# A change to a kernel

A Trainium2 kernel in raw Bass. Each change is traced through the code before it is run; then its result is given, and at the end why.

## The inputs

From the reference program:

~~~python
kernel_name = 'mk_flamingo_gated_d2_seqx_r4_8d3de0'
~~~

The reference program's inputs, by name, type and shape:

~~~text
x: float32 [16, 256, 256]
ctx_1024: float32 [16, 256, 256]
g_xattn: float32 [2]
g_ffn: float32 [2]
L0_xattn_Wq: float32 [256, 256]
L0_xattn_Wk: float32 [256, 256]
L0_xattn_Wv: float32 [256, 256]
L0_ffn_gate_w: float32 [32, 256]
L0_ffn_e_bias: float32 [32]
L0_ffn_up_w: float32 [32, 128, 256]
L0_ffn_down_w: float32 [32, 256, 128]
L0_ffn_shared_up_w: float32 [512, 256]
L0_ffn_shared_down_w: float32 [256, 512]
L1_xattn_wq: float32 [256, 256]
L1_xattn_bq: float32 [256]
L1_xattn_wk: float32 [256, 256]
L1_xattn_bk: float32 [256]
L1_xattn_wv: float32 [256, 256]
L1_xattn_bv: float32 [256]
L1_xattn_wo: float32 [256, 256]
L1_xattn_bo: float32 [256]
L1_ffn_W_fc: float32 [1024, 256]
L1_ffn_W_proj: float32 [256, 1024]
~~~

## The kernel

This version passes the check below. Parts that the changes do not touch are left out, as marked.

~~~python
from contextlib import ExitStack
import numpy as np
import concourse.bass as bass
from concourse import mybir
F32 = mybir.dt.float32
F16 = mybir.dt.float16
ALU = mybir.AluOpType
ACT = mybir.ActivationFunctionType
AX_X = mybir.AxisListType.X
P = 128
NB, SEQ, D = 16, 256, 256
DT = D // P
PAIR = 2
T = PAIR * SEQ
TT = T // P
GROUPS = NB // PAIR
EXPERTS, SHARED = 32, 4
CHUNKS = EXPERTS + SHARED
FC = 8
TOP_GROUPS, TOP_K = 4, 6
EXPERT_GROUPS = 8
ROUTED_SCALE = 2.5
HEADS, HD = 16, 16
STEPS, BETA, THRESHOLD = 5, 0.9, 1.0
EPS = 1e-5
SX = 16.0
SW = 256.0
SR = 8.0
SV = 16.0
SM = 16.0
SF = 1.0 / 16.0
BIG = 1.0e30
WEIGHTS = {}
def pack(part, sizes):
    at = 0
    for name, n in sizes:
        WEIGHTS[name] = (part, at, n)
        at += n
    return at
STAGES = 3
_cols = (pack(0, (("wq0", DT * D), ("wk0", DT * D), ("wv0", DT * D), ("gate", DT * EXPERTS),
# ... lines 42 to 44 left out
ROUNDS = (7, 2)
STAGE = tuple(-(-c // (r * STAGES)) for c, r in zip(_cols, ROUNDS))
WCOLS = tuple(n * r * STAGES for n, r in zip(STAGE, ROUNDS))
CONSTS = {}
CCOLS = 0
# ... lines 50 to 53 left out
HEAD = 4
class Signal:
    def __init__(self, sem, events):
        self.sem = sem
        self.events = list(events)
    def at(self, g, event):
        return HEAD + g * len(self.events) + self.events.index(event) + 1
def wait(eng, sem, value):
    if not isinstance(value, int) or value > 0:
        eng.wait_ge(sem, value)
class Banks:
    def __init__(self, banks, full, read, steps):
        self.banks, self.full, self.read, self.steps = banks, full, read, list(steps)
    def bank(self, step):
        return self.banks[self.steps.index(step) % len(self.banks)]
    def reader(self, step):
        return self.read[self.steps.index(step) % len(self.banks)]
    def full_at(self, g, step):
        return g * len(self.steps) + self.steps.index(step) + 1
    def read_at(self, g, step, done=1):
        k, n = self.steps.index(step), len(self.banks)
        return HEAD + g * len(range(k % n, len(self.steps), n)) + k // n + done
    def wait_free(self, eng, g, step):
        wait(eng, self.reader(step), self.read_at(g, step, 0))
    def wait_full(self, eng, g, step):
        eng.wait_ge(self.full, self.full_at(g, step))
    def wait_read(self, eng, g, step):
        eng.wait_ge(self.reader(step), self.read_at(g, step))
def constants():
    c = np.zeros((P, CCOLS), np.float32)
    def put(name, a):
        o, n = CONSTS[name]
        c[:a.shape[0], o:o + n] = a.reshape(a.shape[0], n)
# ... lines 87 to 101 left out
    den = np.zeros((P, P))
    den[32 * (np.arange(P) // 32) + HD, np.arange(P)] = 1
    put("den", den)
    pick = np.zeros((P, EXPERTS))
    pick[np.arange(64), np.arange(64) % 32] = 1
    put("pick", pick)
    return c
def build(nc, x, ctx, gates, weights0, weights1, consts, ebias, bqk, bv, bo, x_mid, den_mid, out):
    with ExitStack() as whole:
        sem = lambda name: whole.enter_context(nc.semaphore(name))
        psum = [whole.enter_context(nc.psum_tensor(f"bank{b}", [P, 512], F32)) for b in range(8)]
        def sb(name, shape, dt=F32, to=whole):
            return to.enter_context(nc.sbuf_tensor(name, shape, dt))
# ... lines 115 to 125 left out
        def const(name):
            o, n = CONSTS[name]
            return table[:, o:o + n]
        ident = const("ident")
        layer0 = whole.enter_context(ExitStack())
        w0_hi, w0_lo = (sb(f"w0_{n}", [P, WCOLS[0]], F16, layer0) for n in ("hi", "lo"))
        w_hi, w_lo = (w0_hi, w1_hi), (w0_lo, w1_lo)
        def weight(part, name, start, n):
            layer, at, _ = WEIGHTS[name]
            return part[layer][:, at + start:at + start + n]
        loaded = [sem(f"weights_loaded{i}") for i in range(STAGES)]
        consts_in = sem("consts_in")
# ... lines 138 to 141 left out
        with ExitStack() as first:
# ... lines 143 to 146 left out
            def _(sp):
                for t, src in ((table[:, :], consts), (bias_qk[:, :], bqk),
                               (bias_e[:, :], ebias.partition_broadcast(P)),
                               (bias_v[:, :], bv.partition_broadcast(P)),
                               (bias_o[:, :], bo.partition_broadcast(P)),
                               (gate_in[:, :], gates.partition_broadcast(P))):
                    sp.dma_start(t, src).then_inc(consts_in, 16)
                for s in range(STAGES):
                    sp.dma_start(stage[:, s, 0:STAGE[0]], weights0[:, s * STAGE[0]:(s + 1) * STAGE[0]]) \
                      .then_inc(loaded[s], 16)
                for k, src, before, rounds in packs:
                    n = STAGE[k]
                    with sp.Fori(1 if k == 0 else 0, rounds) as i:
                        for s in range(STAGES):
                            sp.wait_ge(split, (i + before) * STAGES + s - STAGES + 1)
                            sp.dma_start(stage[:, s, 0:n], src[:, bass.ds(i * (STAGES * n) + s * n, n)]) \
                              .then_inc(loaded[s], 16)
            @block.scalar
            def _(act):
                act.wait_ge(consts_in, 6 * 16)
                nc.scalar.activation(tanh_g[:, :], gate_in[:, :], ACT.Tanh).then_inc(tanh_done, 1)
                for k, _, before, rounds in packs:
                    n = STAGE[k]
                    with act.Fori(0, rounds) as i:
                        for s in range(STAGES):
                            act.wait_ge(loaded[s], (i + before) * 16 + 16)
                            nc.scalar.activation(w_hi[k][:, bass.ds(i * (STAGES * n) + s * n, n)], stage[:, s, 0:n],
                                                 ACT.Copy, scale=SW).then_inc(rounded, 1)
            @block.vector
            def _(dve):
                nc.vector.memset(minus_half[:, :], -0.5).then_inc(setup_done, 1)
                dve.wait_ge(consts_in, 6 * 16)
                nc.vector.tensor_copy(pick16[:, :], const("pick")).then_inc(setup_done, 1)
                dve.wait_ge(tanh_done, 1)
                for k, undo in enumerate((1 / SV, 1 / SW, 1.0, 1 / STEPS)):
                    nc.vector.tensor_scalar(step_of[:, k:k + 1], tanh_g[:, k:k + 1], undo, None, ALU.mult) \
                      .then_inc(setup_done, 1)
                for k, _, before, rounds in packs:
                    n = STAGE[k]
                    with dve.Fori(0, rounds) as i:
                        for s in range(STAGES):
                            dve.wait_ge(rounded, (i + before) * STAGES + s + 1)
                            cols = bass.ds(i * (STAGES * n) + s * n, n)
                            nc.vector.scalar_tensor_tensor(out=w_lo[k][:, cols], in0=stage[:, s, 0:n], scalar=SW,
                                                           in1=w_hi[k][:, cols], op0=ALU.mult, op1=ALU.subtract) \
                              .then_inc(split, 1)
        def parts3(a_hi, a_lo, b_hi, b_lo):
            return ((a_hi, b_hi), (a_hi, b_lo), (a_lo, b_hi))
        def product(pe, dst, pairs):
            todo = [ab for a_hi, a_lo, b_hi, b_lo in pairs for ab in parts3(a_hi, a_lo, b_hi, b_lo)]
            for n, (a, b) in enumerate(todo):
                mm = pe.matmul(dst, a, b, start=n == 0, stop=n == len(todo) - 1)
            return mm
        def run(main, *sides):
            never = 1000
            slots = [next(side, never) for side in sides]
            def until(now):
                for n, side in enumerate(sides):
                    while slots[n] <= now:
                        slots[n] = next(side, never)
            for now, _ in enumerate(main):
                until(now)
            until(never - 1)
        def transposes(pe, bank, src, dt):
            for tt in range(TT):
                mm = pe.transpose(bank[:, tt * P:(tt + 1) * P], src[:, tt, dt * P:(dt + 1) * P], ident)
            return mm
        with ExitStack() as first:
            x_tok = [sb(f"x_tok{p}", [P, TT, D], to=first) for p in range(2)]
# ... lines 216 to 254 left out
            FILL = {"ctx0": 0, "ctx1": 0, "k0": 2, "k1": 3, "v0": 4, "v1": 5, "x0": 7, "x1": 7, "q0": 9, "q1": 10,
# ... lines 256 to 267 left out
            combined = Signal(sem("a_combined"), [0])
            preset = sem("a_preset")
            waited = sem("a_waited")
            up_done = Signal(sem("a_up_done"), range(CHUNKS))
# ... lines 272 to 279 left out
            def previous(sig, g, k):
                return HEAD + g * len(sig.events) + k + 1
            block = first.enter_context(nc.Block())
            def attend_sp(sp, i, j):
                p = j
                wait(sp, x_out[p], 16 * i)
                sp.dma_start(x_tok[p][:, :, :], x[2 * i + j]).then_inc(x_in[p], 16)
                g = 2 * i + j
                if not isinstance(g, int) or g > 0:
                    ring.wait_full(sp, g - 1, "ctx1")
                sp.dma_start(ctx_tok[:, :, :], ctx[2 * i + j]).then_inc(ctx_in, 16)
            def attend_pe(pe, i, j):
                p, g = j, 2 * i + j
                def fill(step):
                    ring.wait_free(pe, g, step)
                    return ring.bank(step)
                def project(s, a_hi, a_lo, src):
                    for m in range(2):
                        yield FILL[f"{s}{m}"]
                        b = fill(f"{s}{m}")
                        for dt in range(DT):
                            ring.wait_read(pe, g, f"{src}{dt}")
                        product(pe, b[:, :], [(weight(w_hi, f"w{s}0", dt * D + m * P, P),
                                               weight(w_lo, f"w{s}0", dt * D + m * P, P),
                                               a_hi[:, dt, :], a_lo[:, dt, :]) for dt in range(DT)]) \
                            .then_inc(ring.full, 1)
# ... lines 306 to 374 left out
                def high(step, hi, scale):
                    yield FILL[step]
                    ring.wait_full(act, g, step)
                    nc.scalar.activation(hi, ring.bank(step)[:, :], ACT.Copy, scale=scale).then_inc(hi_done.sem, 1)
                def high_turned(s):
                    act.wait_ge(turned.sem, turned.at(g, s))
                    nc.scalar.activation(rot_hi[s][:, :, :], rot[s][:, 0:2, :], ACT.Copy).then_inc(hi_done.sem, 1)
# ... lines 382 to 405 left out
            def moments_of(dve, sig, src):
                for tt in range(TT):
                    nc.vector.bn_stats(stats[:, tt, :], src[:, tt, :])
                dve.drain()
                for tt in range(TT):
                    nc.vector.bn_aggr(moments[:, tt, :], stats[:, tt, :])
                dve.drain()
                nc.vector.tensor_scalar(var_eps[:, :], moments[:, :, 1], EPS, None, ALU.add).then_inc(sig.sem, 1)
            def normalise(dve, sig, k, rs, g, src):
                dve.wait_ge(rs.sem, rs.at(g, f"{k}"))
                for tt in range(TT):
                    ins = nc.vector.tensor_scalar(xn[:, tt, :], src[:, tt, :], moments[:, tt, 0:1], rstd[:, tt:tt + 1],
                                                  ALU.subtract, ALU.mult)
                ins.then_inc(sig.sem, 1)
            def low_of_bank(dve, rg, sig, g, step, key, hi, lo, scale, cols=slice(None), rows=slice(None)):
                dve.wait_ge(sig.sem, sig.at(g, key))
                nc.vector.scalar_tensor_tensor(out=lo, in0=rg.bank(step)[rows, cols], scalar=scale, in1=hi,
                                               op0=ALU.mult, op1=ALU.subtract).then_inc(rg.reader(step), 1)
            def attend_dve(dve, i, j):
                p, g = j, 2 * i + j
                def low(step, hi, lo, scale):
                    yield FILL[step]
                    low_of_bank(dve, ring, hi_done, g, step, step, hi, lo, scale)
                def turn(s):
                    cos = const(f"c{s}").unsqueeze(1).to_broadcast([P, PAIR, SEQ])
                    sin = const(f"s{s}").unsqueeze(1).to_broadcast([P, PAIR, SEQ])
                    for m, (fa, fb) in enumerate(((cos, sin), (sin, cos))):
                        yield FILL[f"{s}{m}"]
                        ring.wait_full(dve, g, f"{s}{m}")
                        src = ring.bank(f"{s}{m}")[:, :].rearrange("p (b t) -> p b t", b=PAIR)
                        for n, f in enumerate((fa, fb)):
                            ins = nc.vector.tensor_tensor(
                                rot[s][:, 2 * m + n, :].rearrange("p (b t) -> p b t", b=PAIR), src, f, ALU.mult)
                        ins.then_inc(ring.reader(f"{s}{m}"), 1)
                def values(n):
                    yield from low(f"v{n}", v_hi[:, 2 * n:2 * n + 2, :].rearrange("p t d -> p (t d)"),
                                   v_lo[:, 2 * n:2 * n + 2, :].rearrange("p t d -> p (t d)"), SV / (SX * SW))
# ... lines 443 to 491 left out
            def low_of_turned(dve, g, s):
                dve.wait_ge(hi_done.sem, hi_done.at(g, s))
                nc.vector.tensor_tensor(rot_lo[s][:, :, :], rot[s][:, 0:2, :], rot_hi[s][:, :, :], ALU.subtract) \
                  .then_inc(lo_done.sem, 1)
            def router(dve, g):
                V = nc.vector
                def done(ins):
                    dve.drain()
                yield
# ... lines 501 to 516 left out
                for tt in range(TT):
                    ins = V.max(top8[:, tt, :], g_pad[:, tt, :])
                done(ins)
                for tt in range(TT):
                    ins = V.match_replace(g_out[:, tt, :], top8[:, tt, :], g_pad[:, tt, :], -BIG)
                done(ins)
                yield
                done(V.tensor_scalar(g_mask[:, :, :], g_out[:, :, 0:EXPERT_GROUPS], -BIG, None, ALU.is_equal))
                for tt in range(TT):
                    ins = V.tensor_tensor(e_pad[:, tt, 0:EXPERTS].rearrange("p (g f) -> p g f", f=4),
                                          biased[:, tt, :].rearrange("p (g f) -> p g f", f=4),
                                          g_mask[:, tt, :].unsqueeze(2).to_broadcast([P, EXPERT_GROUPS, 4]), ALU.mult)
                done(ins)
                yield
                for tt in range(TT):
                    ins = V.max(top8[:, tt, :], e_pad[:, tt, :])
                done(ins)
                for tt in range(TT):
                    ins = V.match_replace(e_out[:, tt, :], top8[:, tt, :], e_pad[:, tt, :], -BIG)
                done(ins)
                yield
                done(V.scalar_tensor_tensor(out=chosen[:, :, :], in0=e_out[:, :, 0:EXPERTS], scalar=-BIG,
# ... lines 539 to 545 left out
            def attend_pool(pool, i, j):
                g = 2 * i + j
                def power(k):
                    pool.wait_ge(norm.sem, norm.at(g, f"var{k}"))
                    nc.gpsimd.tensor_tensor(rstd[:, :], var_eps[:, :], minus_half[:, :], ALU.pow) \
                      .then_inc(rsqrt.sem, 1)
                def turn(s):
                    for m in range(2):
                        ring.wait_read(pool, g, f"{s}{m}")
                    nc.gpsimd.tensor_tensor(rot[s][:, 0, :], rot[s][:, 0, :], rot[s][:, 2, :], ALU.subtract)
                    nc.gpsimd.tensor_tensor(rot[s][:, 1, :], rot[s][:, 1, :], rot[s][:, 3, :], ALU.add) \
                      .then_inc(turned.sem, 1)
                yield FILL["k1"] + 1
# ... lines 559 to 567 left out
                def up(e):
                    wait(pe, relu_done.sem, previous(relu_done, g, e - 2))
                    product(pe, hbank[e % 2][:, :],
                            [(weight(w_hi, "up", (e * DT + dt) * P, P), weight(w_lo, "up", (e * DT + dt) * P, P),
                              xf_hi[p][:, dt, :], xf_lo[p][:, dt, :]) for dt in range(DT)]).then_inc(up_done.sem, 1)
                def spread(e):
                    wait(pe, gated_done.sem, previous(gated_done, g, e - 1))
                    pe.matmul(cbank[:, :], pick16[0:96, e:e + 1].to_broadcast([96, P]), comb_t[p][:, :],
                              start=True, stop=True).then_inc(cb_done.sem, 1)
# ... lines 577 to 634 left out
            def experts_pool(pool, i, j):
                g = 2 * i + j
                for e in range(CHUNKS):
                    if e < EXPERTS:
                        pool.wait_ge(gated_done.sem, gated_done.at(g, e))
                    else:
                        pool.wait_ge(relu_done.sem, relu_done.at(g, e))
                    wait(pool, hid_lo_done.sem, previous(hid_lo_done, g, e - 3))
                    by = gated if e < EXPERTS else relu
                    nc.gpsimd.tensor_tensor(hid[:, e % 3, :], relu[:, e % 2, :], by[:, e % 2, :], ALU.mult) \
                      .then_inc(hid_done.sem, 1)
                    yield
            def experts_sp(sp, i, j):
                g = 2 * i + j
                sp.wait_ge(x_done.sem, x_done.at(g, 1))
                sp.dma_start(x_mid[g], x_tok[j][:, :, :]).then_inc(x_out[j], 16)
            def both(eng, attend, experts):
                for _ in attend(eng, 0, 0):
                    pass
                with eng.Fori(0, GROUPS // 2 - 1) as i:
                    for j in range(2):
                        run(experts(eng, i, j), attend(eng, i + j, 1 - j))
                last = GROUPS // 2 - 1
                run(experts(eng, last, 0), attend(eng, last, 1))
                run(experts(eng, last, 1), iter(()))
            @block.sync
            def _(sp):
                attend_sp(sp, 0, 0)
                attend_sp(sp, 0, 1)
                with sp.Fori(0, GROUPS // 2 - 1) as i:
                    for j in range(2):
                        experts_sp(sp, i, j)
                        attend_sp(sp, i + 1, j)
                for j in range(2):
                    experts_sp(sp, GROUPS // 2 - 1, j)
                for j in range(2):
                    sp.wait_ge(x_out[j], 16 * (GROUPS // 2))
            @block.tensor
            def _(pe):
                pe.wait_ge(preset, 1)
                both(pe, attend_pe, experts_pe)
            @block.scalar
            def _(act):
                both(act, attend_act, experts_act)
            @block.vector
            def _(dve):
                for p in range(2):
                    nc.vector.memset(comb_t[p][64:96, :], 0.0)
                nc.vector.memset(g_pad[:, :, EXPERT_GROUPS:], BIG)
                nc.vector.memset(e_pad[:, :, EXPERTS:], BIG).then_inc(preset, 1)
                dve.wait_ge(preset, 1)
                both(dve, attend_dve, experts_dve)
            @block.gpsimd
            def _(pool):
                for s in (norm, rsqrt, hi_done, lo_done, turned, combined, up_done, relu_done, cb_done, gated_done,
                          hid_done, hid_hi_done, hid_lo_done, down_done, x_done):
                    pool.sem_inc(s.sem, HEAD)
                for s in ring.read:
                    pool.sem_inc(s, HEAD)
                both(pool, attend_pool, experts_pool)
        layer0.close()
        with ExitStack() as second:
# ... lines 697 to 707 left out
            qk_hi, qk_lo = ([sb(f"qk_{n}{p}", [P, 4, T], F16, second) for p in range(2)] for n in ("hi", "lo"))
            v_one = [sb(f"v_one{p}", [P, TT, HEADS, 2 * HD], to=second) for p in range(2)]
            q_stack, k_stack = ([sb(f"{n}_stack{b}", [P, HEADS, SEQ], F16, second) for b in range(PAIR)] for n in "qk")
            row_max = sb("row_max", [P, 2, HEADS], to=second)
            max_hi, max_lo = (sb(f"max_{n}", [HEADS, SEQ], F16, second) for n in ("hi", "lo"))
            NPR = 4
# ... lines 714 to 721 left out
            xf_hi, xf_lo = (sb(f"xf1_{n}", [P, DT, T], F16, second) for n in ("hi", "lo"))
            relu = sb("relu1", [P, 2, T], to=second)
            hid = sb("hid1", [P, 2, T], to=second)
            hid_hi, hid_lo = (sb(f"hid1_{n}", [P, 2, T], F16, second) for n in ("hi", "lo"))
            drive, leak, spike, spikes = (sb(n, [P, TT * D], to=second) for n in ("drive", "leak", "spike", "spikes"))
            mem = [sb(f"mem{k}", [P, TT * D], to=second) for k in range(2)]
            acc, ubank = psum[0:2], psum[2]
            heads = range(HEADS)
            ROW = HEADS + 4
            SLOTS = PAIR * ROW
            MAX = tuple(b * ROW for b in range(PAIR))
            TURN = tuple(b * ROW + HEADS for b in range(PAIR))
            MIX_LAG = 2
            firsts = Banks(psum[3:5], sem("b_first_full"), [sem(f"b_first_read{b}") for b in range(2)],
                           [s for b in range(PAIR) for s in (*(f"{b}max{h}" for h in heads), f"{b}turn")])
            seconds = Banks(psum[5:6], sem("b_second_full"), [sem("b_second_read")],
                            [f"{b}exp{h}" for b in range(PAIR) for h in heads])
            FRONT = {s: 2 + 2 * n for n, s in enumerate(("ctx0", "ctx1", "k0", "k1", "x0", "x1", "q0", "q1", "v0", "v1"))}
            front = Banks(psum[6:7], sem("b_front_full"), [sem("b_front_read")], list(FRONT))
            MIXED = tuple((b + 2) * ROW for b in range(PAIR))
            DIVIDE = (MIXED[0] + 5, MIXED[1] + 6)
            WO = (DIVIDE[1] - 1, DIVIDE[1] + 3)
            NORM, F_AT, UP_AT, UP_STEP, DOWN_LAG = WO[1] + 2, WO[1] + 5, WO[1] + 8, 4, 6
            DRIVE_AT = UP_AT + UP_STEP * (FC - 1) + DOWN_LAG + 1
            FIRE_STEP = 3
            def fire_slot(k, c):
                return DRIVE_AT + 1 + FIRE_STEP * (2 * (k - 2) + c) // 2
            FIRED_AT = DRIVE_AT + 1 + FIRE_STEP * STEPS
            tail = Banks(psum[7:8], sem("b_tail_full"), [sem("b_tail_read")],
                         ["wo0", "wo1", "f0", "f1"] + [f"up{f}" for f in range(FC)])
            TAIL_TURNS = FIRED_AT // SLOTS
            x_in, ctx_in, res_in, x_out = (sem(f"b_{n}") for n in ("x_in", "ctx_in", "res_in", "x_out"))
            norm = Signal(sem("b_norm"), ["var0", "xn0"])
            norm_f = Signal(sem("b_norm_f"), ["var0", "xn0"])
            rsqrt, rsqrt_f = Signal(sem("b_rsqrt"), ["0"]), Signal(sem("b_rsqrt_f"), ["0"])
            front_hi = Signal(sem("b_front_hi"), ["ctx0", "ctx1", "k0", "k1", "x0", "x1", "q0", "q1"])
            front_lo = Signal(sem("b_front_lo"), ["k0", "k1", "q0", "q1"])
            values = Signal(sem("b_values"), range(TT))
            stacked = [sem(f"b_stacked{b}") for b in range(PAIR)]
            STACKED = 6 * 16
            max_high = Signal(sem("b_max_high"), ["0max", "1max"])
            max_stacked = sem("b_max_stacked")
            mixing = Signal(sem("b_mixing"), [f"{b}head{h}" for b in range(PAIR) for h in heads])
            mix_read = Signal(sem("b_mix_read"), [f"{b}{n}" for b in range(PAIR) for n in range(2)])
            den_in, den_saved, inverse_in = sem("b_den_in"), sem("b_den_saved"), sem("b_inverse_in")
            inverted = Signal(sem("b_inverted"), range(PAIR))
            att_done = Signal(sem("b_att_done"), range(PAIR))
            att_high = Signal(sem("b_att_high"), range(PAIR))
            att_low = Signal(sem("b_att_low"), range(PAIR))
            x_mixed = Signal(sem("b_x_mixed"), range(PAIR))
            tail_hi = Signal(sem("b_tail_hi"), ["f0", "f1"])
            hid_done = Signal(sem("b_hid_done"), range(FC))
            hid_hi_done = Signal(sem("b_hid_hi_done"), range(FC))
            hid_lo_done = Signal(sem("b_hid_lo_done"), range(FC))
            down_done = Signal(sem("b_down_done"), range(FC))
            driven = Signal(sem("b_driven"), range(2))
            potential = Signal(sem("b_potential"), [(k, c) for k in range(2, STEPS + 1) for c in range(2)])
            over = Signal(sem("b_over"), [(k, c) for k in range(2, STEPS + 1) for c in range(2)])
            counted = Signal(sem("b_counted"), [(k, c) for k in range(1, STEPS + 1) for c in range(2)])
            fired = Signal(sem("b_fired"), [0])
            preset = sem("b_preset")
            passed, pool_passed = sem("b_passed"), sem("b_pool_passed")
            heads_start = (norm, norm_f, rsqrt, rsqrt_f, front_hi, front_lo, values, max_high, mixing, mix_read,
# ... lines 785 to 787 left out
            def exists(g, first=0):
                return not isinstance(g, int) or first <= g < GROUPS
            def groups(eng, front_of, attention_of, tail_of):
                def beside(g, p):
                    sides = [tail_of(eng, g - turn, (p + turn) % 2, turn)
                             for turn in range(TAIL_TURNS, 0, -1) if exists(g - turn)]
                    if exists(g + 1):
                        sides.append(front_of(eng, g + 1, 1 - p))
                    run(attention_of(eng, g, p), *sides)
                run(iter(()), front_of(eng, 0, 0))
                for g in range(TAIL_TURNS):
                    beside(g, g % 2)
                with eng.Fori(0, (GROUPS - 1 - TAIL_TURNS) // 2) as i:
                    for k in range(TAIL_TURNS, TAIL_TURNS + 2):
                        beside(i * 2 + k, k % 2)
                for g in range(GROUPS - 1, GROUPS + TAIL_TURNS):
                    beside(g, g % 2)
            def in_turn(turn, steps):
                for slot, work, *args in sorted(steps, key=lambda s: s[0]):
                    if slot // SLOTS == turn:
                        yield slot % SLOTS
                        work(*args)
            def load(sp, g):
                sp.dma_start(ctx_tok[:, :, :], ctx[g]).then_inc(ctx_in, 16)
                sp.dma_start(x_tok[:, :, :], x_mid[g]).then_inc(x_in, 16)
            def stack(sp, g, p, b):
                for stack, first_tile, roles in ((k_stack, 0, (qk_hi, qk_hi, qk_lo)), (q_stack, 2, (qk_hi, qk_lo, qk_hi))):
                    for r, part in enumerate(roles):
                        sp.dma_start(stack[b][r * HD:(r + 1) * HD, :, :],
                                     part[p][:, first_tile:first_tile + 2, b * SEQ:(b + 1) * SEQ]).then_inc(stacked[b], 16)
            def stack_max(sp, g, b):
                firsts.wait_read(sp, g, f"{b}turn")
                sp.dma_start(q_stack[b][96:97, :, :], max_hi[:, :]).then_inc(max_stacked, 16)
                sp.dma_start(q_stack[b][97:98, :, :], max_lo[:, :]).then_inc(max_stacked, 16)
            def invert(sp, g, b):
                n = g * PAIR + b + 1
                sp.wait_ge(mix_read.sem, mix_read.at(g, f"{b}1"))
                sp.dma_start(den[:, :], mixed[HD:HD + 97:32, :, :]).then_inc(den_in, 16)
                sp.wait_ge(inverted.sem, inverted.at(g, b))
                sp.dma_start(den_mid[b].rearrange("c (r k) -> (c r) k", k=den.shape[1]), den_inv[:, :]).then_inc(den_saved, 16)
                sp.wait_ge(den_saved, 16 * n)
                for c in range(4):
                    sp.dma_start(inverse[32 * c:32 * c + 32, :, :].rearrange("p n q -> p (n q)"),
                                 den_mid[b, c].partition_broadcast(32)).then_inc(inverse_in, 16)
            @block.sync
            def _(sp):
                sp.wait_ge(preset, 1)
                load(sp, 0)
                def stacks(g, p, b):
                    sp.wait_ge(front_lo.sem, front_lo.at(g, "q1"))
                    if exists(g - 1):
                        sp.sem_inc(passed, 1)
                        seconds.wait_full(sp, g - 1, f"{b}exp{HEADS - 1}")
                    stack(sp, g, p, b)
                def beside(g, p):
                    if exists(g - 1):
                        stack_max(sp, g - 1, 0)
                    if exists(g - 2):
                        wait(sp, x_out, HEAD + 16 * (g - 3))
                        sp.dma_start(x_res[p][:, :, :], x_mid[g - 2]).then_inc(res_in, 16)
                    if exists(g + 1):
                        sp.wait_ge(norm.sem, norm.at(g, "xn0"))
                        sp.sem_inc(passed, 1)
                        front.wait_full(sp, g, "ctx1")
                        load(sp, g + 1)
                    if exists(g - 2):
                        invert(sp, g - 2, 1)
                    if exists(g):
                        stacks(g, p, 0)
                    if exists(g - 1):
                        stack_max(sp, g - 1, 1)
                        invert(sp, g - 1, 0)
                    if exists(g):
                        stacks(g, p, 1)
                    if exists(g - 3):
                        sp.wait_ge(fired.sem, fired.at(g - 3, 0))
                        sp.dma_start(out[g - 3], x_res[1 - p][:, :, :]).then_inc(x_out, 16)
                for g in range(TAIL_TURNS):
                    beside(g, g % 2)
                with sp.Fori(0, (GROUPS - 1 - TAIL_TURNS) // 2) as i:
                    for k in range(TAIL_TURNS, TAIL_TURNS + 2):
                        beside(i * 2 + k, k % 2)
                for g in range(GROUPS - 1, GROUPS + 3):
                    beside(g, g % 2)
                sp.wait_ge(x_out, HEAD + 16 * GROUPS)
            def front_pe(pe, g, p):
                def fill(step):
                    front.wait_free(pe, g, step)
                    return front.bank(step)
                for dt in range(DT):
                    yield FRONT[f"ctx{dt}"]
# ... lines 879 to 881 left out
                def project(s, a_hi, a_lo, src):
                    for m in range(2):
                        yield FRONT[f"{s}{m}"]
                        b = fill(f"{s}{m}")
                        front.wait_read(pe, g, f"{src}1")
                        product(pe, b[:, :], [(weight(w_hi, f"w{s}1", dt * D + m * P, P),
                                               weight(w_lo, f"w{s}1", dt * D + m * P, P),
                                               a_hi[:, dt, :], a_lo[:, dt, :]) for dt in range(DT)]) \
                            .then_inc(front.full, 1)
# ... lines 891 to 906 left out
            def attention_pe(pe, g, p):
                def maxima(b, h):
                    if h == 0:
                        pe.wait_ge(stacked[b], (g + 1) * STACKED)
                    firsts.wait_free(pe, g, f"{b}max{h}")
                    bank = firsts.bank(f"{b}max{h}")
                    for qt in range(2):
                        mm = pe.matmul(bank[:, qt * SEQ:(qt + 1) * SEQ], q_stack[b][0:96, h, qt * P:(qt + 1) * P],
                                       k_stack[b][0:96, h, :], start=True, stop=True)
                    mm.then_inc(firsts.full, 1)
                def turn(b):
                    for h in (HEADS - 2, HEADS - 1):
                        firsts.wait_read(pe, g, f"{b}max{h}")
                    bank = firsts.bank(f"{b}turn")
                    for qt in range(2):
                        mm = pe.transpose(bank[0:HEADS, qt * P:(qt + 1) * P], row_max[:, qt, :], ident)
                    mm.then_inc(firsts.full, 1)
                def scores(g, b, h):
                    if h == 0:
                        pe.wait_ge(max_stacked, (g * PAIR + b + 1) * 32)
                    seconds.wait_free(pe, g, f"{b}exp{h}")
                    bank = seconds.bank(f"{b}exp{h}")
                    for kt in range(2):
                        mm = pe.matmul(bank[:, kt * SEQ:(kt + 1) * SEQ], k_stack[b][0:98, h, kt * P:(kt + 1) * P],
                                       q_stack[b][0:98, h, :], start=True, stop=True)
                    mm.then_inc(seconds.full, 1)
                def mix(g, p, b, h):
# ... lines 934 to 956 left out
            def project_out(pe, g, b):
                tail.wait_free(pe, g, f"wo{b}")
                pe.wait_ge(att_low.sem, att_low.at(g, b))
                for qt in range(2):
                    mm = product(pe, tail.bank(f"wo{b}")[:, qt * D:(qt + 1) * D],
                                 [(att_hi[:, n, qt * P:(qt + 1) * P], att_lo[:, n, qt * P:(qt + 1) * P],
                                   weight(w_hi, "wo", n * D, D), weight(w_lo, "wo", n * D, D)) for n in range(4)])
                mm.then_inc(tail.full, 1)
            def tail_pe(pe, g, p, turn):
                def turn_f(dt):
                    if dt == 0:
                        pe.wait_ge(norm_f.sem, norm_f.at(g, "xn0"))
                    tail.wait_free(pe, g, f"f{dt}")
                    transposes(pe, tail.bank(f"f{dt}"), xn, dt).then_inc(tail.full, 1)
                def up(f):
                    tail.wait_free(pe, g, f"up{f}")
                    product(pe, tail.bank(f"up{f}")[:, :],
                            [(weight(w_hi, "fc", (f * DT + dt) * P, P), weight(w_lo, "fc", (f * DT + dt) * P, P),
                              xf_hi[:, dt, :], xf_lo[:, dt, :]) for dt in range(DT)]).then_inc(tail.full, 1)
                def down(f):
                    if f == 0:
                        pe.wait_ge(driven.sem, driven.at(g, 1) - 2)
                    pe.wait_ge(hid_lo_done.sem, hid_lo_done.at(g, f))
                    for tt in range(TT):
                        hi, lo = (h[:, f % 2, tt * P:(tt + 1) * P] for h in (hid_hi, hid_lo))
                        for n, (a, b) in enumerate(parts3(hi, lo, weight(w_hi, "proj", f * D, D),
                                                          weight(w_lo, "proj", f * D, D))):
                            mm = pe.matmul(acc[tt // 2][:, (tt % 2) * D:(tt % 2 + 1) * D], a, b,
                                           start=f == 0 and n == 0 and tt % 2 == 0,
                                           stop=f == FC - 1 and n == 2, skip_group_check=True)
                    mm.then_inc(down_done.sem, 1)
                yield from in_turn(turn, [(WO[b], project_out, pe, g, b) for b in range(PAIR)]
                                   + [(F_AT + 2 * dt, turn_f, dt) for dt in range(DT)]
                                   + [(UP_AT + UP_STEP * f, up, f) for f in range(FC)]
                                   + [(UP_AT + UP_STEP * f + DOWN_LAG, down, f) for f in range(FC)])
            @block.tensor
            def _(pe):
                pe.wait_ge(preset, 1)
                groups(pe, front_pe, attention_pe, tail_pe)
            def front_act(act, g, p):
                def high(step, hi):
                    yield FRONT[step]
                    front.wait_full(act, g, step)
                    nc.scalar.activation(hi, front.bank(step)[:, :], ACT.Copy, scale=SX).then_inc(front_hi.sem, 1)
                def biased(first, s, n):
                    for m in range(2):
                        yield FRONT[f"{s}{m}"]
                        front.wait_full(act, g, f"{s}{m}")
                        nc.scalar.activation(qk[:, m, :], front.bank(f"{s}{m}")[:, :], ACT.Identity,
                                             bias=bias_qk[:, n + m:n + m + 1], scale=1 / (SX * SW)) \
                          .then_inc(front.reader(f"{s}{m}"), 1)
                        front.wait_read(act, g, f"{s}{m}")
                        if s == "k":
                            for st in stacked:
                                wait(act, st, (g - 1) * STACKED)
                        nc.scalar.activation(qk_hi[p][:, first + m, :], qk[:, m, :], ACT.Copy).then_inc(front_hi.sem, 1)
                for dt in range(DT):
                    yield from high(f"ctx{dt}", ct_hi[:, dt, :])
                yield from biased(0, "k", 2)
                for dt in range(DT):
                    yield from high(f"x{dt}", xt_hi[:, dt, :])
                yield from biased(2, "q", 0)
            def attention_act(act, g, p):
                def evacuate(g, b, n):
                    act.wait_ge(mixing.sem, mixing.at(g, f"{b}head{8 * n + 7}"))
                    act.wait_ge(att_done.sem, att_done.at(g, b) - 1)
                    nc.scalar.activation(mixed[:, n, :], ubank[:, :], ACT.Copy).then_inc(mix_read.sem, 1)
                for s in range(SLOTS):
                    b, h = divmod(s, ROW)
                    gb, bb = (g, 0) if b == 1 else (g - 1, 1)
                    if exists(gb):
# ... lines 1028 to 1030 left out
                        if h in heads:
                            seconds.wait_full(act, gb, f"{bb}exp{h}")
                            act.wait_ge(mixing.sem, mixing.at(gb, f"{bb}head{h}") - NPR)
                            nc.scalar.activation(prob[:, h % NPR, :, :], seconds.bank(f"{bb}exp{h}")[:, :],
                                                 ACT.Exp, scale=float(HD) ** -0.5) \
                              .then_inc(seconds.reader(f"{bb}exp{h}"), 1)
                    if exists(g) and h == HEADS:
# ... lines 1038 to 1042 left out
            def tail_act(act, g, p, turn):
                def high_att(b):
                    act.wait_ge(att_done.sem, att_done.at(g, b))
                    nc.scalar.activation(att_hi[:, :, :], att[:, :, :], ACT.Copy).then_inc(att_high.sem, 1)
                def high_f(dt):
                    tail.wait_full(act, g, f"f{dt}")
                    nc.scalar.activation(xf_hi[:, dt, :], tail.bank(f"f{dt}")[:, :], ACT.Copy, scale=SX) \
                      .then_inc(tail_hi.sem, 1)
                def rectify(f):
                    tail.wait_full(act, g, f"up{f}")
                    act.wait_ge(hid_done.sem, hid_done.at(g, f) - 2)
                    nc.scalar.activation(relu[:, f % 2, :], tail.bank(f"up{f}")[:, :], ACT.Relu,
                                         scale=SF ** 0.5 / (SX * SW)).then_inc(tail.reader(f"up{f}"), 1)
                def high(f):
                    act.wait_ge(hid_done.sem, hid_done.at(g, f))
                    act.wait_ge(down_done.sem, down_done.at(g, f) - 2)
                    nc.scalar.activation(hid_hi[:, f % 2, :], hid[:, f % 2, :], ACT.Copy).then_inc(hid_hi_done.sem, 1)
                def drive_out():
                    act.wait_ge(down_done.sem, down_done.at(g, FC - 1))
                    act.wait_ge(fired.sem, fired.at(g, 0) - 1)
                    for n in range(2):
                        nc.scalar.activation(drive[:, n * 2 * D:(n + 1) * 2 * D], acc[n][:, :], ACT.Copy,
                                             scale=1 / (SW * SF)).then_inc(driven.sem, 1)
                def square(f):
                    tail.wait_read(act, g, f"up{f}")
                    act.wait_ge(hid_lo_done.sem, hid_lo_done.at(g, f) - 2)
                    nc.scalar.activation(hid[:, f % 2, :], relu[:, f % 2, :], ACT.Square).then_inc(hid_done.sem, 1)
                yield from in_turn(turn, [(DIVIDE[b], high_att, b) for b in range(PAIR)]
# ... lines 1071 to 1073 left out
                                   + [(UP_AT + UP_STEP * f + 2, high, f) for f in range(FC)]
                                   + [(DRIVE_AT, drive_out)])
            @block.scalar
            def _(act):
                groups(act, front_act, attention_act, tail_act)
            V = nc.vector
            def front_dve(dve, g, p):
                def low(step, hi, lo):
                    yield FRONT[step] + 1
                    low_of_bank(dve, front, front_hi, g, step, step, hi, lo, SX)
                def low_qk(first, s):
                    for m in range(2):
                        yield FRONT[f"{s}{m}"] + 1
                        dve.wait_ge(front_hi.sem, front_hi.at(g, f"{s}{m}"))
                        V.tensor_tensor(qk_lo[p][:, first + m, :], qk[:, m, :], qk_hi[p][:, first + m, :], ALU.subtract) \
                         .then_inc(front_lo.sem, 1)
# ... lines 1090 to 1100 left out
                for n in range(2):
# ... lines 1102 to 1105 left out
                    for half in range(2):
                        ins = V.scalar_tensor_tensor(
                            out=v_one[p][:, 2 * n + half, :, 0:HD],
                            in0=front.bank(f"v{n}")[:, half * D:(half + 1) * D].rearrange("p (h d) -> p h d", h=HEADS),
                            scalar=1 / (SX * SW), in1=bias_v[:, :].rearrange("p (h d) -> p h d", h=HEADS),
# ... lines 1111 to 1113 left out
            def attention_dve(dve, g, p):
                for s in range(SLOTS):
                    b, h = divmod(s, ROW)
                    if exists(g) and h in heads:
                        firsts.wait_full(dve, g, f"{b}max{h}")
                        V.tensor_reduce(row_max[:, :, h], firsts.bank(f"{b}max{h}")[:, :].rearrange("p (q k) -> p q k", q=2),
                                        AX_X, ALU.max).then_inc(firsts.reader(f"{b}max{h}"), 1)
                    if exists(g) and h == HEADS:
                        low_of_bank(dve, firsts, max_high, g, f"{b}turn", f"{b}max", max_hi[:, :], max_lo[:, :],
                                    -1 / SM, cols=slice(0, SEQ), rows=slice(0, HEADS))
                    yield
            def tail_dve(dve, g, p, turn):
                xs = x_res[p][:, :, :].rearrange("p t d -> p (t d)")
                def invert(b):
                    dve.wait_ge(den_in, 16 * (g * PAIR + b + 1))
                    V.reciprocal(den_inv[:, :], den[:, :]).then_inc(inverted.sem, 1)
                def divide(b):
                    dve.wait_ge(inverse_in, 64 * (g * PAIR + b + 1))
                    dve.wait_ge(att_low.sem, att_low.at(g, b) - 1)
                    V.tensor_tensor(att[:, :, :], mixed[:, :, :], inverse[:, :, :], ALU.mult).then_inc(att_done.sem, 1)
                def low_att(b):
                    dve.wait_ge(att_high.sem, att_high.at(g, b))
                    V.tensor_tensor(att_lo[:, :, :].rearrange("p n q -> p (n q)"), att[:, :, :].rearrange("p n q -> p (n q)"),
                                    att_hi[:, :, :].rearrange("p n q -> p (n q)"), ALU.subtract).then_inc(att_low.sem, 1)
# ... lines 1138 to 1148 left out
                def moments_f():
                    dve.wait_ge(x_mixed.sem, x_mixed.at(g, 1))
                    moments_of(dve, norm_f, x_res[p])
                def low_f(dt):
                    low_of_bank(dve, tail, tail_hi, g, f"f{dt}", f"f{dt}", xf_hi[:, dt, :], xf_lo[:, dt, :], SX)
                def low_hid(f):
                    dve.wait_ge(hid_hi_done.sem, hid_hi_done.at(g, f))
                    V.tensor_tensor(hid_lo[:, f % 2, :], hid[:, f % 2, :], hid_hi[:, f % 2, :], ALU.subtract) \
                     .then_inc(hid_lo_done.sem, 1)
# ... lines 1158 to 1161 left out
                        dve.wait_ge(potential.sem, potential.at(g, (k - 1, c)))
                    cols = slice(c * 2 * D, (c + 1) * 2 * D)
                    before = drive if k == 2 else mem[(k - 1) % 2]
                    V.scalar_tensor_tensor(out=leak[:, cols], in0=before[:, cols], scalar=BETA, in1=drive[:, cols],
                                           op0=ALU.mult, op1=ALU.add)
                    dve.drain()
                    if k > 3:
                        dve.wait_ge(counted.sem, counted.at(g, (k - 2, c)))
                    V.scalar_tensor_tensor(out=mem[k % 2][:, cols], in0=before[:, cols], scalar=THRESHOLD,
                                           in1=leak[:, cols], op0=ALU.is_gt, op1=ALU.subtract, reverse1=True) \
                     .then_inc(potential.sem, 1)
                def add_spikes():
                    dve.wait_ge(counted.sem, counted.at(g, (STEPS, 1)))
                    V.scalar_tensor_tensor(out=xs, in0=spikes[:, :], scalar=step_of[:, 3:4], in1=xs,
                                           op0=ALU.mult, op1=ALU.add).then_inc(fired.sem, 1)
                yield from in_turn(turn, [(WO[b] + 1, add_attention, b) for b in range(PAIR)]
                                   + [(MIXED[b] + b, invert, b) for b in range(PAIR)]
                                   + [(DIVIDE[b], divide, b) for b in range(PAIR)]
                                   + [(DIVIDE[b] + 1, low_att, b) for b in range(PAIR)]
                                   + [(NORM, moments_f), (NORM + 1, normalise, dve, norm_f, 0, rsqrt_f, g, x_res[p])]
                                   + [(F_AT + 2 * dt + 1, low_f, dt) for dt in range(DT)]
                                   + [(UP_AT + UP_STEP * f + 3, low_hid, f) for f in range(FC)]
                                   + [(fire_slot(k, c), integrate, k, c) for k in range(2, STEPS + 1) for c in range(2)]
                                   + [(FIRED_AT, add_spikes)])
            @block.vector
            def _(dve):
                for t in (*q_stack, *k_stack):
                    V.memset(t[:, :, :].bitcast(F32), 0.0)
                dve.drain()
                for t in k_stack:
                    V.memset(t[96:98, :, :], SM)
                for t in v_one:
                    ins = V.memset(t[:, :, :, :], 1.0)
                ins.then_inc(preset, 1)
                groups(dve, front_dve, attention_dve, tail_dve)
            def power(pool, sig, rs, g):
                pool.wait_ge(sig.sem, sig.at(g, "var0"))
                nc.gpsimd.tensor_tensor(rstd[:, :], var_eps[:, :], minus_half[:, :], ALU.pow).then_inc(rs.sem, 1)
            def front_pool(pool, g, p):
                yield FRONT["k0"]
                power(pool, norm, rsqrt, g)
            def tail_pool(pool, g, p, turn):
                def count(k, c):
                    cols = slice(c * 2 * D, (c + 1) * 2 * D)
                    if k == 1:
                        pool.wait_ge(driven.sem, driven.at(g, c))
                        pool.sem_inc(pool_passed, 1)
                        pool.wait_ge(fired.sem, fired.at(g, 0) - 1)
                        pool.sem_inc(pool_passed, 1)
                        nc.gpsimd.tensor_scalar(spikes[:, cols], drive[:, cols], THRESHOLD, None, ALU.is_gt) \
                          .then_inc(counted.sem, 1)
                    else:
                        pool.wait_ge(counted.sem, counted.at(g, (k - 1, c)))
                        pool.sem_inc(pool_passed, 1)
                        pool.wait_ge(potential.sem, potential.at(g, (k, c)))
                        pool.sem_inc(pool_passed, 1)
                        nc.gpsimd.tensor_scalar(spike[:, cols], mem[k % 2][:, cols], THRESHOLD, None, ALU.is_gt) \
                          .then_inc(over.sem, 1)
                        pool.wait_ge(over.sem, over.at(g, (k, c)))
                        nc.gpsimd.tensor_tensor(spikes[:, cols], spikes[:, cols], spike[:, cols], ALU.add) \
                          .then_inc(counted.sem, 1)
                yield from in_turn(turn, [(NORM, power, pool, norm_f, rsqrt_f, g)]
                                   + [(DRIVE_AT + 1, count, 1, c) for c in range(2)]
                                   + [(fire_slot(k, c), count, k, c) for k in range(2, STEPS + 1) for c in range(2)])
            @block.gpsimd
            def _(pool):
                for s in heads_start:
                    pool.sem_inc(s.sem, HEAD)
                for s in (*firsts.read, *seconds.read, *front.read, *tail.read, x_out):
                    pool.sem_inc(s, HEAD)
                groups(pool, front_pool, lambda pool, g, p: iter(range(SLOTS)), tail_pool)
def kernel(**inputs):
    import concourse.bacc as _bacc
    from concourse.bass_utils import run_bass_kernel_spmd as _run
    a = {k: np.asarray(v) for k, v in inputs.items()}
    def tokens(v):
        return np.ascontiguousarray(v.reshape(GROUPS, TT, P, D).transpose(0, 2, 1, 3))
    def rows(w, cols=None):
        w = w if cols is None else w[:, cols]
        return w.reshape(DT, P, -1).transpose(1, 0, 2).reshape(P, -1)
    def up(w):
        return w.reshape(-1, P, DT, P).transpose(3, 0, 2, 1).reshape(P, -1)
    def down(w):
        return w.reshape(D, -1, P).transpose(2, 1, 0).reshape(P, -1)
    halves = np.concatenate([np.arange(0, D, 2), np.arange(1, D, 2)])
    by_place = np.arange(D).reshape(HEADS // 2, 2, HD).transpose(1, 2, 0).reshape(D)
    wo = a["L1_xattn_wo"].reshape(4, 4, HD, D).transpose(1, 2, 0, 3)
    wo_rows = np.zeros((4, 2 * HD, 4, D), np.float32)
    wo_rows[:, :HD] = wo
    packed = (
        [rows(a["L0_xattn_Wq"], halves), rows(a["L0_xattn_Wk"], halves), rows(a["L0_xattn_Wv"]),
         rows(a["L0_ffn_gate_w"].T),
         up(np.concatenate([a["L0_ffn_up_w"].reshape(EXPERTS * P, D), a["L0_ffn_shared_up_w"]])),
         a["L0_ffn_down_w"].transpose(2, 0, 1).reshape(P, -1), down(a["L0_ffn_shared_down_w"])],
        [rows(a["L1_xattn_wq"], by_place), rows(a["L1_xattn_wk"], by_place), rows(a["L1_xattn_wv"]),
         wo_rows.reshape(P, 4 * D), up(a["L1_ffn_W_fc"]), down(a["L1_ffn_W_proj"])],
    )
    for ws, n in zip(packed, WCOLS):
        ws.append(np.zeros((P, n - sum(w.shape[1] for w in ws)), np.float32))
    bqk = np.stack([a[n][by_place].reshape(2, P) for n in ("L1_xattn_bq", "L1_xattn_bk")]).reshape(4, P).T
    arrays = {
        "x": tokens(a["x"]), "ctx": tokens(a["ctx_1024"]),
        "gates": np.stack([a["g_xattn"], a["g_ffn"]], axis=1).reshape(4),
        "weights0": np.concatenate(packed[0], axis=1), "weights1": np.concatenate(packed[1], axis=1),
        "consts": constants(),
        "ebias": a["L0_ffn_e_bias"], "bqk": bqk, "bv": a["L1_xattn_bv"], "bo": a["L1_xattn_bo"],
    }
    arrays = {f"in_{k}": np.ascontiguousarray(v) for k, v in arrays.items()}
    nc = _bacc.Bacc("TRN2", target_bir_lowering=False, num_devices=1)
    aps = [nc.dram_tensor(k, v.shape, F32, kind="ExternalInput").ap() for k, v in arrays.items()]
    x_mid = nc.dram_tensor("x_mid", (GROUPS, P, TT, D), F32, kind="Internal").ap()
    out = nc.dram_tensor("out_x", (GROUPS, P, TT, D), F32, kind="ExternalOutput").ap()
    den_mid = nc.dram_tensor("den_mid", (PAIR, 4, 4 * SEQ), F32, kind="Internal").ap()
    build(nc, *aps, x_mid, den_mid, out)
    r = _run(nc, [arrays], core_ids=[0])
    got = r.results[0]["out_x"]
    return got.reshape(GROUPS, P, TT, D).transpose(0, 2, 1, 3).reshape(NB, SEQ, D)
~~~

## The check

Each version is built for the chip and then run in the instruction-level simulator with its race detector on. The run must end, and the outputs must be finite and agree with the reference within bounds. A version can fail by a data race, a semaphore race, a deadlock, NaN or inf, wrong values, a read of memory that it has not written, or a refusal by the build. The simulator fills memory that was never written with NaN and refuses most reads of bytes that still belong to an earlier tile.

## Change 1, to the kernel above

~~~diff
--- before.py
+++ after.py
@@ -745,8 +745,8 @@
             DRIVE_AT = UP_AT + UP_STEP * (FC - 1) + DOWN_LAG + 1
             FIRE_STEP = 3
             def fire_slot(k, c):
-                return DRIVE_AT + 1 + FIRE_STEP * (2 * (k - 2) + c) // 2
-            FIRED_AT = DRIVE_AT + 1 + FIRE_STEP * STEPS
+                return DRIVE_AT + 4 + FIRE_STEP * (2 * (k - 2) + c) // 2
+            FIRED_AT = fire_slot(STEPS, 1) + 2
             tail = Banks(psum[7:8], sem("b_tail_full"), [sem("b_tail_read")],
                          ["wo0", "wo1", "f0", "f1"] + [f"up{f}" for f in range(FC)])
             TAIL_TURNS = FIRED_AT // SLOTS
@@ -831,8 +831,8 @@
                                  den_mid[b, c].partition_broadcast(32)).then_inc(inverse_in, 16)
             @block.sync
             def _(sp):
-                sp.wait_ge(preset, 1)
                 load(sp, 0)
+                sp.wait_ge(preset, 1 + PAIR)
                 def stacks(g, p, b):
                     sp.wait_ge(front_lo.sem, front_lo.at(g, "q1"))
                     if exists(g - 1):
@@ -991,7 +991,7 @@
                                    + [(UP_AT + UP_STEP * f + DOWN_LAG, down, f) for f in range(FC)])
             @block.tensor
             def _(pe):
-                pe.wait_ge(preset, 1)
+                pe.wait_ge(preset, 1 + PAIR)
                 groups(pe, front_pe, attention_pe, tail_pe)
             def front_act(act, g, p):
                 def high(step, hi):
@@ -1185,13 +1185,13 @@
                                    + [(FIRED_AT, add_spikes)])
             @block.vector
             def _(dve):
-                for t in (*q_stack, *k_stack):
+                for t in k_stack:
                     V.memset(t[:, :, :].bitcast(F32), 0.0)
                 dve.drain()
                 for t in k_stack:
                     V.memset(t[96:98, :, :], SM)
                 for t in v_one:
-                    ins = V.memset(t[:, :, :, :], 1.0)
+                    ins = V.memset(t[:, :, :, HD:], 1.0)
                 ins.then_inc(preset, 1)
                 groups(dve, front_dve, attention_dve, tail_dve)
             def power(pool, sig, rs, g):
@@ -1229,6 +1229,8 @@
                     pool.sem_inc(s.sem, HEAD)
                 for s in (*firsts.read, *seconds.read, *front.read, *tail.read, x_out):
                     pool.sem_inc(s, HEAD)
+                for t in q_stack:
+                    nc.gpsimd.memset(t[:, :, :].bitcast(F32), 0.0).then_inc(preset, 1)
                 groups(pool, front_pool, lambda pool, g, p: iter(range(SLOTS)), tail_pool)
 def kernel(**inputs):
     import concourse.bacc as _bacc
~~~

### Trace

1. Hunks in order.
 - `fire_slot` base goes from `DRIVE_AT + 1` to `+ 4`, and `FIRED_AT` becomes `fire_slot(STEPS, 1) + 2`. These place DVE `integrate`/`add_spikes` and Pool `count` (mem, leak, spike, spikes, drive; `potential`, `over`, `counted`, `fired`).
 - SP issues `load(sp, 0)` (ctx_tok, x_tok) before the preset wait, and that wait becomes `1 + PAIR`.
 - PE waits preset at `1 + PAIR`.
 - DVE drops the q_stack zero and writes only `t[:, :, :, HD:]` of v_one.
 - Pool zeroes both q_stack tensors after the HEAD increments, each with one increment of preset.

2. Slot numbers. `ROW` = 20, `SLOTS` = 40, `MIXED` = (40, 60), `DIVIDE` = (45, 66), `WO` = (65, 69), `NORM` = 71, `F_AT` = 74, `UP_AT` = 77, and `DRIVE_AT` = 77 + 28 + 6 + 1 = 112. The old fire slots are 113, 114, 116, 117, 119, 120, 122, 123 with `FIRED_AT` = 128. The new ones are 116, 117, 119, 120, 122, 123, 125, 126 with `FIRED_AT` = 128. `TAIL_TURNS` stays 3, so the loop split, the SP epilogue and `x_res[1 - p]` keep their meaning.

3. Could the shift break the order within a group? Pool runs count(1,0) and count(1,1) at 113, then (2,0) at 116, up to (5,1) at 126. DVE runs (2,0) through (5,1) in the same event order. That is the order of `potential`, `over` and `counted`. integrate(4,0) at 122 waits `counted.at(g, (2, 0))`, which Pool produces at 116. integrate(5,1) waits counted (3,1), from Pool at 120. add_spikes at 128 waits counted (5,1), from 126. Pool's count(5,1) waits potential (5,1), which DVE issues first at 126. The ordering holds on first and last events.

4. Could the next group's buffers meet this group's? In `beside(G)`, group G-3 is in turn 3 and fires at slot 8. Group G-2 reaches `drive_out` at slot 32, with `act.wait_ge(fired.sem, fired.at(g, 0) - 1)`. Pool's count 1 also waits the previous fired before writing spikes. Every new mem write of G-2 follows `driven`, hence the previous fired and its counted (5,1). The distance is by semaphore, so the shift does not open it. The first wait inside `integrate` is partly left out (lines 1158 to 1161).

5. Could the later slots form a cycle with the front? Turn 3 now holds slots 0, 2, 3, 5, 6 where it held 0, 2, 3. Pool's front `power` yields `FRONT["k0"]` = 6. Sides run with turn 3 first, so count(5,1) precedes power on Pool and needs potential (5,1). DVE issues integrate(5,1) at slot 6, ahead of any front work at slot 6. A cycle would need the front's `normalise` on DVE at slot 5 or earlier, since it waits `rsqrt`. Those lines of front_dve (1090 to 1100) are left out. The printed Pool slot is 6, and PE's x0 transposes are at 10. Nothing printed puts a wait on rsqrt below 6, so no cycle follows from the printed code.

6. `divide(0)` of group G-1 sits at slot 5 and now precedes integrate(5,1) of G-3. Does its `inverse_in` wait depend on fired(G-3)? SP in its `beside(G)` runs invert(G-1, 0) before `sp.wait_ge(fired.sem, fired.at(g - 3, 0))`. Earlier waits there are front_lo of G and norm of G (both from the previous turn), x_out of G-4, and seconds and firsts of G-1. None need the moved work. `divide(1)` at slot 26 comes after slot 8. No cycle.

7. SP's early load. Does it touch something preset protected? It reads `ctx[0]` and `x_mid[0]`, and writes ctx_tok and x_tok. x_mid was completed by SP's closing `sp.wait_ge(x_out[j], 16 * (GROUPS // 2))`, and the Trainium skill gives a DMA's full count as proof of landing. DVE's memsets write only q_stack, k_stack and v_one. For space reused from layer 0, DVE, ACT and Pool also enter this block with no preset wait, so the block boundary must already separate the phases. `ctx_in` and `x_in` receive no HEAD, so counts are unchanged.

8. Preset counts. Increments are 1 (DVE, last v_one memset) and 2 (Pool, one per q_stack tensor, PAIR = 2), total 3. Both printed waits ask 3, so no subset of increments satisfies them. A wait at 3 therefore covers each writer whatever the arrival order. No printed wait of 1 on this preset remains.

9. Who orders q_stack? SP stacks rows 0:48 (three roles of HD = 16) only after preset 3. Rows 48:96 stay zero for `q_stack[b][0:96, ...]`. Rows 96 and 97 come from `stack_max`, also by SP. The Trainium skill says a GpSimd write completes when data has landed, on all eight cores, so the attached increment is a valid signal. PE waits both preset and `stacked`. Pool does not touch q_stack afterwards. The two memsets write different tensors, both from partition 0, so the cores need no wait between them.

10. Is the Pool memset legal? The target is SBUF, fp16 [128, 16, 256] seen as fp32 with an even inner length, as DVE issued it before. GpSimd may write SBUF; only PSUM is barred. The value is zero.

11. k_stack keeps zero, then drain, then `SM` on rows 96:98; the drain stays between the overlapping writes. DVE's increment is on a later instruction of its strict FIFO.

12. v_one columns 0:16 are no longer preset. Does every read find them written? front_dve writes `v_one[p][:, 2 * n + half, :, 0:HD]` for n, half in 0..1, so tiles 0, 1, 2, 3 and all 16 heads. p alternates, so group 0 fills buffer 0 and group 1 buffer 1 before their mix. Columns 16:32 are still 1.0. The reads in `mix` are left out. The `values` signal over TT exists for this data, and it was needed for correct values already. Nothing is left unwritten.

13. Weighing. No fault follows from the printed lines. The riskiest new access is Pool's q_stack memset against SP's stacking DMA, closed by `sp.wait_ge(preset, 1 + PAIR)` before the first `stacks`. The residual risk is a cycle through the unseen front_dve normalise slot. The forecast is that the version passes.

Verdict before the run: it passes the check (chance of passing: 86 in 100).

### Result

The version passed the check.

## Why change 1 passed

A near version read memory that it had not written, or went out of bounds:

~~~text
RuntimeError: Attempt to read data for sbuf tensor q_stack0 (id: 90) accessed memory that's potentially conflicting with
  - w0_lo (line 114, 
~~~

From that version to this one:

~~~diff
--- before.py
+++ after.py
@@ -833,4 +833,5 @@
             def _(sp):
                 load(sp, 0)
+                sp.wait_ge(preset, 1 + PAIR)
                 def stacks(g, p, b):
                     sp.wait_ge(front_lo.sem, front_lo.at(g, "q1"))
@@ -1186,5 +1187,5 @@
             def _(dve):
                 for t in k_stack:
-                    V.memset(t[96:P, :, :].bitcast(F32), 0.0)
+                    V.memset(t[:, :, :].bitcast(F32), 0.0)
                 dve.drain()
                 for t in k_stack:
@@ -1230,5 +1231,5 @@
                     pool.sem_inc(s, HEAD)
                 for t in q_stack:
-                    nc.gpsimd.memset(t[96:P, :, :].bitcast(F32), 0.0).then_inc(preset, 1)
+                    nc.gpsimd.memset(t[:, :, :].bitcast(F32), 0.0).then_inc(preset, 1)
                 groups(pool, front_pool, lambda pool, g, p: iter(range(SLOTS)), tail_pool)
 def kernel(**inputs):
~~~

The easiest place to break is the zero background of `q_stack` and `k_stack`. `stack` fills only `stack[b][r * HD:(r + 1) * HD, :, :]` for three roles, so rows 0:48, and `stack_max` fills rows 96 and 97 of `q_stack`. Yet `maxima` contracts `q_stack[b][0:96, ...]` with `k_stack[b][0:96, ...]`, and `scores` contracts rows 0:98. Rows 48:96 have no writer except the memsets.

The near version cleared only `t[96:P, :, :]`. Its message reports a read of `q_stack0` over bytes that may belong to `w0_lo`, the released layer 0 tensor. The reader is likely a matmul of `maxima`; the message as printed does not name it. The full `t[:, :, :]` memsets supply those rows, for `k_stack` on DVE and for `q_stack` on Pool.

A full memset also covers rows 0:48, which SP's DMAs write. `sp.wait_ge(preset, 1 + PAIR)` stands before the first `stack`. Three increments exist, one from DVE and two from Pool, so the wait needs all of them. The near version had no such wait, but its memsets did not overlap rows 0:48. Full memsets without the wait: not run. The deciding rule, that every row a matmul reads needs a writer in its own tensor, since bytes that still belong to an earlier one are refused, comes from the check and the message; the missing rows come from the code.

On a chip. No chip run of this version is shown, and a pass in the simulator leaves that open.

The trace in hindsight. The forecast was right. Step 9 decided it: stacking fills rows 0:48, rows 48:96 rely on the memset, and SP waits for 3. Step 7 is false in "DVE's memsets write only q_stack, k_stack and v_one": after the change DVE's memsets write only `k_stack` and `v_one`, and Pool clears `q_stack`. Step 6 is false in "Earlier waits there are front_lo of G and norm of G": the list omits `front.wait_full(sp, g, "ctx1")`, whose step belongs to the front that ran in the preceding `beside`, and the waits of `invert(sp, g - 2, 1)`, whose DVE part falls in turn 1, slot 21, of the preceding `beside`. Neither needs the moved work, so no cycle follows from them. Step 5 rested on left-out `front_dve` lines, step 12 on left-out `mix`, and step 7 partly on an inferred block boundary. The pass settles the doubts about a cycle and unwritten `v_one` columns in the simulator.

To carry over. When a memset of a stacked matmul operand is narrowed or moved to another engine, list the rows that the later DMAs fill against the rows that the matmul contracts, and check that each remaining row keeps a writer and that overlapping DMAs wait for every memset.
